# A change to a kernel

A Trainium2 kernel in Tile for eight cores. Each change is traced through the code before it is run; then its result is given, and at the end why.

## The inputs

From the reference program:

~~~python
kernel_name = 'mk_xattn_seq_d1_seqx_r2_40f633'
~~~

The reference program's inputs, by name, type and shape, before any split over the cores:

~~~text
x: bfloat16 [2, 2048, 640]
ctx_2048: bfloat16 [2, 154, 1024]
fside_S_0: bfloat16 [2048]
L0_xattn_W_q: bfloat16 [640, 640]
L0_xattn_W_k: bfloat16 [1024, 640]
L0_xattn_W_v: bfloat16 [1024, 640]
L0_xattn_W_k_ip: bfloat16 [1024, 640]
L0_xattn_W_v_ip: bfloat16 [1024, 640]
L0_xattn_W_out: bfloat16 [640, 640]
L0_xattn_b_out: bfloat16 [640]
~~~

## The kernel

This version passes the check below.

~~~python
from concourse import mybir
import concourse.bass as bass
from concourse.libnrt import PhysicalAddress, get_dma_mask_from_physical, logical_to_physical_core_id
F32 = mybir.dt.float32
BF = mybir.dt.bfloat16
AF = mybir.ActivationFunctionType
ALU = mybir.AluOpType
AX = mybir.AxisListType
ET = mybir.EngineType
EPS2 = 1e-24
LNS = 2.0 ** 20
SCALE = 32 ** -0.5
ZMIN, ZMAX = 1e-6, 1e15
FIRST = {2: (0, 1), 3: (1, 0)}
RNMAX = (EPS2 * LNS) ** -0.5
GROUPS = [list(range(8))]
QUARTER = ("core_b", "hbm")
def input_shard_spec():
    return {
        "x": ("core_a", QUARTER, None),
        "ctx_2048": ("core_a", None, None),
        "fside_S_0": (QUARTER,),
        "L0_xattn_W_k": (None, QUARTER),
        "L0_xattn_W_v": (None, QUARTER),
        "L0_xattn_W_k_ip": (None, QUARTER),
        "L0_xattn_W_v_ip": (None, QUARTER),
    }
def _phys(arm, rank):
    base = arm.logical - arm.logical % 8
    return logical_to_physical_core_id(base + rank, arm.node_id_4, trn_type="TRN2")
def kernel(tc, ins, outs):
    nc = tc.nc
    out = outs[0]
    x = ins["x"].rearrange("b s c -> (b s) c").rearrange("(p k) c -> p k c", k=4)
    ctx = ins["ctx_2048"].rearrange("b t e -> (b t) e")
    out_t = out.rearrange("b s c -> (b s) c").rearrange("(r p k) c -> p r k c", p=128, k=4)
    with (
        tc.sbuf_pool(name="const", bufs=1) as cp,
        tc.sbuf_pool(name="work", bufs=2) as wp,
        tc.sbuf_pool(name="prod", bufs=8) as ep,
        tc.sbuf_pool(name="exact", bufs=1) as fp,
        tc.psum_pool(name="psc", bufs=2) as psc,
        tc.psum_pool(name="pgm", bufs=2) as pgm,
        tc.psum_pool(name="pgl", bufs=1) as pgl,
        tc.psum_pool(name="pvz", bufs=1) as pvz,
        tc.psum_pool(name="pmi", bufs=1) as pmi,
        tc.manual_schedule(engines={ET.PE, ET.Activation, ET.DVE, ET.Pool, ET.SP}),
    ):
        def ct(shape, dt, name):
            return cp.tile(shape, dt, name=name)
        V, A, T, P = nc.vector, nc.scalar, nc.tensor, nc.gpsimd
        ctxm = ct([128, 1024], BF, "ctxm")
        ctxl = ct([26, 1024], BF, "ctxl")
        wk, wv, wki, wvi = (ct([128, 8, 160], BF, n) for n in ("wk", "wv", "wki", "wvi"))
        wq = ct([128, 5, 640], BF, "wq")
        wout = ct([128, 5, 640], BF, "wout")
        xs = ct([128, 4, 640], BF, "xs")
        mask = ct([128, 4], BF, "mask")
        nc.sync.dma_start(out=ctxm[:], in_=ctx[0:128, :])
        nc.scalar.dma_start(out=ctxl[:], in_=ctx[128:154, :])
        wkv = lambda n: ins["L0_xattn_W_" + n].rearrange("(p k) c -> p k c", k=8)
        wq_t = ins["L0_xattn_W_q"].rearrange("(p k) c -> p k c", k=5)
        nc.sync.dma_start(out=wk[:], in_=wkv("k"))
        nc.sync.dma_start(out=wv[:], in_=wkv("v"))
        nc.sync.dma_start(out=xs[:], in_=x)
        nc.sync.dma_start(out=wq[:, :, 0:256], in_=wq_t[:, :, 0:256])
        nc.sync.dma_start(out=wq[:, :, 256:384], in_=wq_t[:, :, 256:384])
        warm = ct([128, 512], BF, "warm")
        V.memset(warm[:], 0.0)
        ident = ct([128, 128], BF, "ident")
        P.memset(ident[:], 0.0)
        P.affine_select(out=ident[:], in_=ident[:], compare_op=ALU.not_equal, fill=1.0,
                        base=0, pattern=[[-1, 128]], channel_multiplier=1)
        ones = ct([128, 1], BF, "ones")
        kbd = ct([128, 5, 128], BF, "kbd")
        kip = ct([128, 5, 16], BF, "kip")
        vipt = ct([128, 480], BF, "vipt")
        gbd = ct([128, 128], BF, "gbd")
        bdv = ct([128, 5, 148], BF, "bdv")
        g2ml = ct([128, 32], BF, "g2ml")
        bdone = ct([128, 4], BF, "bdone")
        vmm = ct([128, 20, 37], BF, "vmm")
        V.memset(ones[:], 1.0)
        ipn = ct([128, 160], BF, "ipn")
        esel = ct([128, 8], BF, "esel")
        for n in range(2):
            V.tensor_tensor(esel[:, 4 * n:4 * n + 4], ident[:, 64 * n + 28:64 * n + 32], ident[:, 64 * n + 60:64 * n + 64], ALU.add)
        for t in (kbd, kip, vipt, gbd, g2ml, bdone):
            V.memset(t[:], 0.0)
        zsel = ct([128, 4], BF, "zsel")
        V.tensor_copy(zsel[:], ident[:, 22:128:32])
        for j in range(4):
            V.memset(bdone[32 * j:32 * j + 22, j:j + 1], 1.0)
            V.memset(gbd[32 * j:32 * j + 22, 32 * j + 22:32 * j + 23], 1.0)
        V.memset(g2ml[:, 22:23], 1.0)
        P.memset(bdv[:], 0.0)
        P.memset(vmm[:, :, 36:37], 1.0)
        for j in range(4):
            P.memset(bdv[32 * j:32 * j + 22, :, 37 * j + 36:37 * j + 37], 1.0)
        A.preload_act_table_set("natural_log_exp_and_others")
        one26 = ct([26, 128], BF, "one26")
        V.memset(one26[:], 1.0)
        sel = ct([22, 4, 32], BF, "sel")
        V.memset(sel[:], 0.0)
        V.tensor_copy(sel[:, :, 0:22], ident[0:22, 0:22].unsqueeze(1).to_broadcast([22, 4, 22]))
        junk = ct([26, 1024], BF, "junk")
        ssq = ct([26, 1], F32, "ssq")
        A.activation(junk[:], ctxl[:], AF.Square, accum_out=ssq[:])
        pw = psc.tile([128, 512], F32, name="sc")
        for _ in range(8):
            T.matmul(pw[:], lhsT=warm[:, 0:128], rhs=warm[:], start=True, stop=True)
        ctxT = ct([128, 8, 154], BF, "ctxT")
        ptm = [p.tile([128, 2, 128], BF, name=n) for p, n in ((psc, "sc"), (pgl, "gl"), (psc, "sc"), (pmi, "mi"))]
        ptl = pgm.tile([128, 8, 26], BF, name="gm")
        for k in range(8):
            T.transpose(ptl[:, k, :], ctxl[:, k::8], ident[0:26, 0:26])
        V.tensor_copy(ctxT[:, :, 128:154], ptl[:])
        for k in range(8):
            T.transpose(ptm[k // 2][:, k % 2, :], ctxm[:, k::8], ident[:])
            if k % 2:
                (A.copy if k % 4 == 3 else V.tensor_copy)(ctxT[:, k - 1:k + 1, 0:128], ptm[k // 2][:])
        kA = ct([128, 150], BF, "kA")
        kB = ct([32, 150], BF, "kB")
        vms = ct([128, 160], BF, "vms")
        vls = ct([22, 160], BF, "vls")
        V.tensor_scalar(ssq[:], ssq[:], EPS2, None, ALU.max)
        rip = ct([26, 1], F32, "rip")
        A.activation(rip[:], ssq[:], AF.Ln, scale=LNS)
        A.activation(rip[:], rip[:], AF.Exp, scale=-0.5)
        rsel = ct([26, 4], BF, "rsel")
        V.tensor_scalar(rsel[:], ident[0:26, 22:26], rip[:], LNS ** 0.5, ALU.mult, ALU.mult)
        pk = pvz.tile([128, 150], F32, name="vza")
        for k in range(8):
            T.matmul(pk[:], lhsT=wk[:, k, 0:128], rhs=ctxT[:, k, 0:150], start=k == 0, stop=k == 7)
        V.tensor_copy(kA[:], pk[:])
        pv = psc.tile([128, 160], F32, name="sc")
        for k in range(8):
            T.matmul(pv[:], lhsT=ctxT[:, k, 0:128], rhs=wv[:, k, :], start=k == 0, stop=k == 7)
        A.copy(vms[:], pv[:])
        p4 = pvz.tile([128, 160], F32, name="vzb")
        for k in range(8):
            for c0, w, lhsT, rhs in ((0, 22, ctxT[:, k, 128:150], wv[:, k, :]), (96, 32, wk[:, k, 128:160], ctxT[:, k, 0:150])):
                T.matmul(p4[c0:c0 + w, 0:rhs.shape[-1]], lhsT=lhsT, rhs=rhs, start=k == 0, stop=k == 7, skip_group_check=True,
                         tile_position=(0, c0))
        V.tensor_copy(vls[:], p4[0:22, :])
        A.copy(kB[:], p4[96:128, 0:150])
        pgx = pgm.tile([22, 26], F32, name="gm")
        for k in range(8):
            T.matmul(pgx[:], lhsT=ctxT[:, k, 128:150], rhs=ctxT[:, k, 128:154], start=k == 0, stop=k == 7)
        prip = pmi.tile([128, 4], F32, name="mi")
        T.matmul(prip[:], lhsT=one26[:], rhs=rsel[:], start=True, stop=True)
        pg = pgm.tile([128, 154], F32, name="gm")
        for k in range(8):
            T.matmul(pg[:], lhsT=ctxT[:, k, 0:128], rhs=ctxT[:, k, 0:154], start=k == 0, stop=k == 7)
        kT = ct([128, 5, 150], BF, "kT")
        kx = ct([128, 5, 8], BF, "kx")
        kxA = ct([128, 8], BF, "kxA")
        kxB = ct([32, 8], BF, "kxB")
        vm4 = ct([128, 640], BF, "vm4")
        vl4 = ct([22, 640], BF, "vl4")
        recv = [ct([128, 8, 640], BF, f"recv{i}") for i in range(4)]
        mine = [ct([128, 640], BF, f"mine{i}") for i in range(4)]
        with tc.collective(replica_groups=GROUPS, shared_outs=[kT[:], kx[:], vm4[:], vl4[:], *[r[:] for r in recv]], sems=14) as cc:
            def exchange(sem, pieces_of):
                for arm in tc.SwitchCoreId([ET.Pool]):
                    r = arm.logical % 8
                    b, q = r // 4, r % 4
                    me = _phys(arm, r)
                    taken = 0
                    transfers = []
                    for q2 in range(4):
                        to = _phys(arm, b * 4 + q2)
                        pa = PhysicalAddress.from_phys(to, node_id=arm.node_id_4)
                        free = get_dma_mask_from_physical(me, to) & ~taken
                        es = [e for e in range(16) if free >> e & 1][:4]
                        assert len(es) == 4
                        m = sum(1 << e for e in es)
                        taken |= m
                        pieces = [([src], [bass.Dst(ap, rid=pa.rid, pnc=pa.pnc, write_sem=sem.sem)]) for src, ap in pieces_of(q)]
                        transfers.append(bass.RemoteDMATransfer(dma_engine_mask=m, pieces=pieces))
                    cc.remote_dma_fused(transfers)
            def head(q, n, t):
                g, j = divmod(5 * q + n, 4)
                return t[32 * j:32 * j + 32, g, :]
            exchange(cc.sems[0], lambda q: [(vms[:], vm4[:, 160 * q:160 * q + 160]), (vls[:], vl4[:, 160 * q:160 * q + 160])]
                     + [(kA[32 * n:32 * n + 32, :] if n < 4 else kB[:], head(q, n, kT)) for n in range(5)])
            P.memset(wq[0:1, 0, 384:385], 0.0)
            nc.sync.dma_start(out=wq[:, :, 384:640], in_=wq_t[:, :, 384:640])
            nc.sync.dma_start(out=wki[:], in_=wkv("k_ip"))
            nc.sync.dma_start(out=wvi[:], in_=wkv("v_ip"))
            nc.sync.dma_start(out=mask[:], in_=ins["fside_S_0"].rearrange("(p k) -> p k", k=4))
            nc.sync.dma_start(out=wout[:], in_=ins["L0_xattn_W_out"].rearrange("(g p) c -> p g c", g=5))
            us = ct([81, 640], BF, "us")
            nc.sync.dma_start(out=us[80:81, :], in_=ins["L0_xattn_b_out"][:].unsqueeze(0))
            cc.wait_inc(cc.sems[0], 16, acquire=[kT[:], vm4[:], vl4[:]])
            xT = ct([128, 5, 512], BF, "xT")
            def xtr(k):
                pool, name = ((psc, "sc"), (psc, "sc"), (pvz, "vza"), (pvz, "vzb"), (pmi, "mi"))[k]
                pt = pool.tile([128, 512], BF, name=name)
                for st in range(4):
                    T.transpose(pt[:, st * 128:(st + 1) * 128], xs[:, st, k::5], ident[:])
                (V.tensor_copy if k % 2 == 0 else A.copy)(xT[:, k, :], pt[:])
            xtr(0)
            gls = ct([22, 26], BF, "gls")
            V.tensor_copy(gls[:], pgx[:])
            xtr(1)
            ripb = ct([128, 4], F32, "ripb")
            V.tensor_copy(ripb[:], prip[:])
            xtr(2)
            gmm = ct([128, 128], BF, "gmm")
            V.tensor_scalar(g2ml[:, 0:22], pg[:, 128:150], 2.0, None, ALU.mult)
            V.tensor_copy(gmm[:], pg[:, 0:128])
            V.tensor_tensor(vmm[:, :, 32:36], pg[:, 150:154].unsqueeze(1).to_broadcast([128, 20, 4]), ripb[:].unsqueeze(1).to_broadcast([128, 20, 4]), ALU.mult)
            xtr(3)
            pr = pgl.tile([128, 26], F32, name="gl")
            T.matmul(pr[:], lhsT=sel[:].rearrange("p a b -> p (a b)"), rhs=gls[:], start=True, stop=True)
            xtr(4)
            qT = ct([128, 5, 512], BF, "qT")
            def qproj(g):
                pq = (pgm if g in (0, 2) else pmi).tile([128, 512], F32, name="gm" if g in (0, 2) else "mi")
                for k in range(5):
                    T.matmul(pq[:], lhsT=wq[:, k, 128 * g:128 * g + 128], rhs=xT[:, k, :], start=k == 0, stop=k == 4)
                V.tensor_copy(qT[:, g, :], pq[:])
            qproj(0)
            for j in range(4):
                R = slice(32 * j, 32 * j + 32)
                P.tensor_copy(kbd[R, :, 32 * j:32 * j + 22], kT[R, :, 128:150])
            P.tensor_copy(vmm[:, :, 0:32], vm4[:].rearrange("p (h d) -> p h d", d=32))
            vlv = vl4[:].rearrange("p (g j d) -> p g j d", j=4, d=32)
            for j in range(4):
                R = slice(32 * j, 32 * j + 32)
                P.tensor_copy(bdv[32 * j:32 * j + 22, :, 37 * j:37 * j + 32], vlv[:, :, j, :])
            def ip_project():
                pn = pmi.tile([128, 160], F32, name="mi")
                for k in range(4):
                    for c in range(4):
                        kk = k + 4 * (c % 2)
                        T.matmul(pn[32 * c:32 * c + 32, :], lhsT=ctxT[:, kk, 122:154], rhs=(wvi if c > 1 else wki)[:, kk, :], start=k == 0,
                                 stop=k == 3, skip_group_check=True, tile_position=(0, 32 * c))
                V.tensor_copy(ipn[:], pn[:])
            def ip_exchange():
                pi = pgm.tile([128, 16], F32, name="gm")
                T.matmul(pi[:, 0:8], lhsT=ipn[:, 0:128], rhs=esel[:], start=True, stop=True, skip_group_check=True)
                T.matmul(pi[0:32, 8:16], lhsT=ipn[:, 128:160], rhs=esel[:], start=False, stop=True, skip_group_check=True)
                V.tensor_copy(kxA[:], pi[:, 0:8])
                V.tensor_copy(kxB[:], pi[0:32, 8:16])
                exchange(cc.sems[13], lambda q: [(kxA[32 * n:32 * n + 32, :] if n < 4 else kxB[:], head(q, n, kx)) for n in range(5)])
                cc.wait_inc(cc.sems[13], 16, acquire=[kx[:]])
                for j in range(4):
                    R = slice(32 * j, 32 * j + 32)
                    P.tensor_copy(kip[R, :, 4 * j:4 * j + 4], kx[R, :, 0:4])
                for j in range(4):
                    R = slice(32 * j, 32 * j + 32)
                    P.tensor_copy(vipt[R].rearrange("p (g c) -> p g c", c=96)[:, :, 4 * j:4 * j + 4], kx[R, :, 4:8])
            maskf = ct([128, 4], F32, "maskf")
            P.tensor_copy(maskf[:], mask[:])
            pipt = [ct([128, 81], BF, f"pip{n}") for n in range(2)]
            for t in pipt:
                P.memset(t[:, 80:81], 1.0)
            def build_us(hf):
                C = slice(320 * hf, 320 * hf + 320)
                pu = (psc if hf else pmi).tile([80, 320], F32, name="sc" if hf else "mi")
                for g in (0, 2, 4, 1, 3):
                    r0 = 32 * (g // 2)
                    r1 = min(r0 + 32, 80)
                    T.matmul(pu[r0:r1, :], lhsT=vipt[:, 80 * g + r0:80 * g + r1], rhs=wout[:, g, C], start=g % 2 == 0, stop=g % 2 == 1 or g == 4,
                             skip_group_check=True, tile_position=(0, r0))
                V.tensor_copy(us[0:80, C], pu[:])
            em = [ct([128, 4, 512], BF, f"em{g}") for g in range(5)]
            eL = ct([128, 5, 512], BF, "eL")
            pL = ct([128, 5, 512], BF, "pL")
            pd0 = [ct([128, 4, 128], BF, f"pd0_{g}") for g in range(5)]
            gb0 = {g: ct([128, 4, 128], BF, f"gb0_{g}") for g in (0, 2)}
            rows = lambda i: slice(128 * i, 128 * i + 128)
            flat = lambda t: t.rearrange("p a b -> p (a b)")
            st_ = [dict() for _ in range(4)]
            def scores(g):
                ts = [pool.tile([128, 512], F32, name=name) for pool, name in ((psc, "sc"), (psc, "sc"), (pvz, "vza"), (pvz, "vzb"))]
                for j, t in enumerate(ts):
                    R = slice(32 * j, 32 * j + 32)
                    T.matmul(t[:], lhsT=kT[R, g, 0:128], rhs=qT[R, g, :], start=True, stop=True)
                for j, t in enumerate(ts):
                    A.activation(em[g][:, j, :], t[:], AF.Exp, scale=SCALE)
            def scores_left(g):
                t = pgm.tile([128, 512], F32, name="gm")
                T.matmul(t[:], lhsT=kbd[:, g, :], rhs=qT[:, g, :], start=True, stop=True)
                A.activation(eL[:, g, :], t[:], AF.Exp, scale=SCALE)
            def gram_left(g):
                gl = pgl.tile([128, 512], F32, name="gl")
                for j in range(4):
                    T.matmul(gl[32 * j:32 * j + 32, :], lhsT=g2ml[:], rhs=em[g][:, j, :], start=True, stop=False, skip_group_check=True)
                T.matmul(gl[:], lhsT=gbd[:], rhs=eL[:, g, :], start=False, stop=True, skip_group_check=True)
                V.tensor_tensor(pL[:, g, :], gl[:], eL[:, g, :], ALU.mult)
            def vz_of(i, g):
                S = st_[i]
                return (S["vza"], g) if g < 3 else (S["vzb"], g - 3)
            def gram_main(i, g, later=False):
                e = em[g][:, :, rows(i)]
                gm = pgm.tile([128, 4, 128], F32, name="gm")
                T.matmul(gm[:], lhsT=gmm[:], rhs=e, start=True, stop=True)
                st_[i]["pd", g] = pd = pd0[g] if i == 0 else ep.tile([128, 4, 128], BF, name="pd")
                if g in (0, 2):
                    gb = gb0[g] if i == 0 else ep.tile([128, 4, 128], BF, name="gb")
                    A.copy(gb[:], gm[:])
                    mult = lambda: P.tensor_tensor(pd[:], gb[:], e, ALU.mult)
                else:
                    mult = lambda: V.tensor_tensor(pd[:], gm[:], e, ALU.mult)
                if later:
                    return mult
                mult()
            def values(i, g):
                S = st_[i]
                if g == 0 and "vza" not in S:
                    S["vza"] = pvz.tile([128, 492], F32, name="vza")
                if g == 3 and "vzb" not in S:
                    S["vzb"] = pvz.tile([128, 428], F32, name="vzb")
                vz, gg = vz_of(i, g)
                ao = 444 if g < 3 else 296
                v = vz[:, 148 * gg:148 * gg + 148]
                T.matmul(v, lhsT=eL[:, g, rows(i)], rhs=bdv[:, g, :], start=gg == 0, stop=False, skip_group_check=True)
                for j in range(4):
                    T.matmul(v[:, 37 * j:37 * j + 37], lhsT=em[g][:, j, rows(i)], rhs=vmm[:, 4 * g + j, :], start=False, stop=True, skip_group_check=True)
                T.matmul(vz[:, ao + 16 * gg:ao + 16 * gg + 16], lhsT=qT[:, g, rows(i)], rhs=kip[:, g, :], start=False, stop=True, skip_group_check=True)
            def s_main(i, g):
                S = st_[i]
                if g == 0:
                    S["S"] = psc.tile([128, 20], F32, name="sc")
                pd = S["pd", g]
                for j in range(4):
                    c = 4 * g + j
                    T.matmul(S["S"][:, c:c + 1], lhsT=pd[:, j, :], rhs=ones[:], start=c == 0, stop=False, skip_group_check=True)
            def s_left(i):
                for g in range(5):
                    T.matmul(st_[i]["S"][:, 4 * g:4 * g + 4], lhsT=pL[:, g, rows(i)], rhs=bdone[:], start=False, stop=True, skip_group_check=True)
            okb = ct([128, 80], BF, "okb")
            def zsums(zs, g):
                for i in range(4):
                    c = 16 * g + 4 * i
                    T.matmul(zs[:, c:c + 4], lhsT=pL[:, g, rows(i)], rhs=zsel[:], start=c == 0, stop=True, skip_group_check=True)
            def zcheck(zs, c0, c1):
                zc = zs[:, c0:c1]
                ok = ct([128, c1 - c0], F32, f"ok{c0}")
                V.tensor_scalar(ok[:], zc, ZMIN, None, ALU.is_ge)
                V.scalar_tensor_tensor(okb[:, c0:c1], zc, ZMAX, ok[:], ALU.is_le, ALU.mult)
            def zcount():
                pc = pmi.tile([1, 80], F32, name="mi")
                T.matmul(pc[:], lhsT=ones[:], rhs=okb[:], start=True, stop=True)
                cnt = ct([1, 1], mybir.dt.int32, "cnt")
                with nc.allow_low_precision(reason="whole numbers up to 10240"):
                    V.tensor_reduce(cnt[:], pc[:], axis=AX.X, op=ALU.add)
                return cnt
            def exact(cnt):
                n_ok = nc.values_load(cnt[:], engines=(ET.PE, ET.Activation, ET.DVE, ET.Pool))
                with tc.If(n_ok < 10240, preferred_fallthrough_block=True):
                    for g in range(5):
                        t = psc.tile([128, 512], F32, name="sc")
                        T.matmul(t[:], lhsT=kbd[:, g, :], rhs=qT[:, g, :], start=True, stop=True)
                        low = fp.tile([128, 512], F32, name="low")
                        V.tensor_copy(low[:], t[:])
                        for j in range(4):
                            R, RL = slice(32 * j, 32 * j + 32), slice(32 * j, 32 * j + 22)
                            t = psc.tile([128, 512], F32, name="sc")
                            T.matmul(t[:], lhsT=kT[R, g, 0:128], rhs=qT[R, g, :], start=True, stop=True)
                            raw, mxa, lft, mxl = (fp.tile([128, 512], F32, name=n) for n in ("raw", "mxa", "lft", "mxl"))
                            V.tensor_copy(raw[:], t[:])
                            P.memset(lft[:], -3e38)
                            P.tensor_copy(lft[0:22], low[RL])
                            P.partition_all_reduce(mxl[:], lft[:], 128, bass.bass_isa.ReduceOp.max)
                            P.partition_all_reduce(mxa[:], raw[:], 128, bass.bass_isa.ReduceOp.max)
                            V.tensor_tensor(mxa[:], mxa[:], mxl[:], ALU.max)
                            V.tensor_tensor(raw[:], raw[:], mxa[:], ALU.subtract)
                            V.tensor_tensor(low[RL], low[RL], mxa[RL], ALU.subtract)
                            A.activation(em[g][:, j, :], raw[:], AF.Exp, scale=SCALE)
                        A.activation(eL[:, g, :], low[:], AF.Exp, scale=SCALE)
                        gram_left(g)
                        gram_main(0, g, later=g == 2)
                        values(0, g)
                    run(norm(0, 0), norm(0, 1))
            def state(i):
                S = st_[i]
                for n, sh, dt in (("zr", [128, 20], F32), ("zr2", [128, 20], F32), ("sn", [128, 20, 4], F32), ("rn", [128, 20], F32),
                                  ("at", [128, 20, 32], BF), ("asb", [128, 20, 4], F32)):
                    S[n] = wp.tile(sh, dt, name=n)
            def norm(i, part):
                S = st_[i]
                vz, h0, nh = (S["vzb"], 12, 8) if part else (S["vza"], 0, 12)
                H = slice(h0, h0 + nh)
                t = vz[:, 0:37 * nh].rearrange("p (h c) -> p h c", c=37)
                zr = S["zr"]
                def over_z(dst, src, w):
                    V.tensor_tensor(dst, src, zr[:, H].unsqueeze(2).to_broadcast([128, nh, w]), ALU.mult)
                return [lambda: V.reciprocal(zr[:, H], t[:, :, 36]),
                        lambda: V.tensor_copy(S["asb"][:, H, :], vz[:, 37 * nh:41 * nh].rearrange("p (h n) -> p h n", n=4)),
                        lambda: V.tensor_tensor(S["zr2"][:, H], zr[:, H], zr[:, H], ALU.mult),
                        lambda: over_z(S["sn"][:, H, :], t[:, :, 32:36], 4),
                        lambda: over_z(S["at"][:, H, :], t[:, :, 0:32], 32)]
            def at_pool(i, part):
                S = st_[i]
                vz, h0, nh = (S["vzb"], 12, 8) if part else (S["vza"], 0, 12)
                H = slice(h0, h0 + nh)
                if not part:
                    S["vs"] = wp.tile([128, 20, 32], F32, name="vs")
                A.copy(S["vs"][:, H, :], vz[:, 0:37 * nh].rearrange("p (h c) -> p h c", c=37)[:, :, 0:32])
                S["atp", part] = lambda: P.tensor_tensor(S["at"][:, H, :], S["vs"][:, H, :], S["zr"][:, H].unsqueeze(2).to_broadcast([128, nh, 32]), ALU.mult)
            def norms(i):
                rn = st_[i]["rn"]
                V.scalar_tensor_tensor(rn[:], st_[i]["S"][:], 1e-30, st_[i]["zr2"][:], ALU.max, ALU.mult)
                A.activation(rn[:], rn[:], AF.Ln, scale=LNS)
                A.activation(rn[:], rn[:], AF.Exp, scale=-0.5)
            def fuse(i):
                S = st_[i]
                f = wp.tile([128, 20, 4], F32, name="f")
                mx = wp.tile([128, 20], F32, name="mx")
                S["pe"] = pe = wp.tile([128, 20, 4], F32, name="pe")
                def last():
                    V.tensor_tensor(f[:], f[:], mx[:].unsqueeze(2).to_broadcast([128, 20, 4]), ALU.subtract)
                    A.activation(pe[:], f[:], AF.Exp, scale=0.5 * LNS ** 0.5)
                return [lambda: V.scalar_tensor_tensor(f[:], S["rn"][:].unsqueeze(2).to_broadcast([128, 20, 4]), RNMAX, S["sn"][:], ALU.min, ALU.mult),
                        lambda: V.scalar_tensor_tensor(f[:], S["asb"][:], 2.0 * SCALE * LNS ** -0.5, f[:], ALU.mult, ALU.add),
                        lambda: V.tensor_reduce(mx[:], f[:], axis=AX.X, op=ALU.max),
                        last]
            def ip_probs(i):
                S = st_[i]
                sm = wp.tile([128, 20], F32, name="sm")
                pip = pipt[i % 2][:, 0:80].rearrange("p (h n) -> p h n", n=4)
                return [lambda: V.tensor_reduce(sm[:], S["pe"][:], axis=AX.X, op=ALU.add),
                        lambda: V.reciprocal(sm[:], sm[:]),
                        lambda: V.scalar_tensor_tensor(pip, S["pe"][:], maskf[:, i:i + 1], sm[:].unsqueeze(2).to_broadcast([128, 20, 4]), ALU.mult, ALU.mult)]
            def run(*lists):
                for k in range(max(map(len, lists))):
                    for ops in lists:
                        if k < len(ops):
                            ops[k]()
            def tr_at(i, g0=0, g1=5):
                S = st_[i]
                pt = psc.tile([128, 5, 128], BF, name="sc")
                atf = flat(S["at"][:])
                for g in range(g0, g1):
                    T.transpose(pt[:, g, :], atf[:, 128 * g:128 * g + 128], ident[:])
                if g0 == 0:
                    S["aT"] = wp.tile([128, 5, 128], BF, name="aT")
                A.copy(S["aT"][:, g0:g1, :], pt[:, g0:g1, :])
            def tr_ip(i):
                S = st_[i]
                pt = psc.tile([81, 128], BF, name="sc")
                T.transpose(pt[:], pipt[i % 2][:], ident[:])
                S["pT"] = pT = wp.tile([81, 128], BF, name="pT")
                A.copy(pT[:], pt[:])
            def direct(i):
                return i > 0
            def residual(i, hf):
                S = st_[i]
                if i == 3:
                    po = (pgm if hf else pvz).tile([128, 320], F32, name="gm" if hf else "vza")
                else:
                    po = (pgl if hf else pmi).tile([128, 320], F32, name="gl" if hf else "mi")
                S["po", hf] = po
                if direct(i):
                    T.matmul(po[:], lhsT=ident[:], rhs=xs[:, i, 320 * hf:320 * hf + 320], start=True, stop=False)
            def outproj(i, hf, g0=0, g1=5):
                S = st_[i]
                for g in range(g0, g1):
                    T.matmul(S["po", hf][:], lhsT=S["aT"][:, g, :], rhs=wout[:, g, 320 * hf:320 * hf + 320], start=g == 0 and not direct(i), stop=False)
            def outproj_ip(i, hf):
                S = st_[i]
                C = slice(320 * hf, 320 * hf + 320)
                po = S["po", hf]
                T.matmul(po[:], lhsT=S["pT"][:], rhs=us[:, C], start=False, stop=True)
                if direct(i):
                    (V.tensor_copy if (i, hf) in ((2, 1), (3, 0)) else A.copy)(mine[i][:, C], po[:])
                else:
                    tmp = wp.tile([128, 320], F32, name="tmp")
                    A.copy(tmp[:], po[:])
                    P.tensor_tensor(mine[i][:, C], tmp[:], xs[:, i, C], ALU.add)
            def send(*blocks):
                for arm in tc.SwitchCoreId([ET.Pool, ET.SP]):
                    r = arm.logical % 8
                    root = _phys(arm, 0)
                    masks = [get_dma_mask_from_physical(_phys(arm, q), root) for q in range(8)]
                    for i in blocks:
                        if i < 2:
                            parts = ((0, 640, 1 + 2 * i),)
                        else:
                            parts = tuple((320 * h, 320 * h + 320, 4 * i - 3 + 2 * n) for n, h in enumerate(FIRST[i]))
                        if r == 0:
                            nc.sync.dma_start(out=out_t[:, 0, i, :], in_=mine[i][:])
                            for c0, c1, n in parts:
                                for far, (q0, q1) in enumerate(((1, 4), (4, 8))):
                                    arrivals = sum(bin(m).count("1") for m in masks[q0:q1])
                                    got = recv[i][:, q0:q1, c0:c1]
                                    cc.wait_inc(cc.sems[n + far], arrivals, acquire=[got])
                                    nc.sync.dma_start(out=out_t[:, q0:q1, i, c0:c1], in_=got)
                        else:
                            pa = PhysicalAddress.from_phys(root, node_id=arm.node_id_4)
                            for c0, c1, n in parts:
                                cc.remote_dma(recv[i][:, r, c0:c1], mine[i][:, c0:c1], remote_sem=cc.sems[n + (r >= 4)], pid=pa.pnc,
                                              routing_id=pa.rid, dma_engine_mask=masks[r])
            def keep_busy(n):
                pw = psc.tile([128, 512], F32, name="sc")
                for _ in range(n):
                    T.matmul(pw[:], lhsT=warm[:, 0:128], rhs=warm[:], start=True, stop=True)
            qproj(1)
            for j in range(4):
                R = slice(32 * j, 32 * j + 32)
                V.tensor_copy(gbd[R, 32 * j:32 * j + 22], pr[R, 0:22])
            for j in range(4):
                R = slice(32 * j, 32 * j + 32)
                V.tensor_tensor(bdv[R, :, 37 * j + 32:37 * j + 36], pr[R, 22:26].unsqueeze(1).to_broadcast([32, 5, 4]), ripb[R].unsqueeze(1).to_broadcast([32, 5, 4]), ALU.mult)
            for g in range(5):
                scores(g)
                if 0 < g < 4:
                    gram_left(g - 1)
                scores_left(g)
                if g == 4:
                    gram_left(3)
                if g < 3:
                    qproj(g + 2)
                if g == 0:
                    ip_project()
                elif g == 1:
                    ip_exchange()
                elif g == 3:
                    build_us(0)
            build_us(1)
            state(0)
            gram_left(4)
            gram_main(0, 0)
            gram_main(0, 1)
            values(0, 0)
            zs = psc.tile([128, 80], F32, name="sc")
            for g in range(5):
                zsums(zs, g)
            zcheck(zs, 0, 80)
            gram_main(0, 3)
            values(0, 1)
            cnt = zcount()
            gram_main(0, 4)
            values(0, 2)
            gram_2 = gram_main(0, 2, later=True)
            values(0, 3)
            values(0, 4)
            exact(cnt)
            run(norm(0, 0))
            run(norm(0, 1))
            gram_2()
            gram_main(1, 0)
            for g in (0, 1, 3):
                s_main(0, g)
            values(1, 0)
            values(1, 1)
            s_main(0, 2)
            for i in range(1, 4):
                p = i - 1
                state(i)
                s_main(p, 4)
                s_left(p)
                norms(p)
                gram_main(i, 1)
                values(i, 2)
                tr_at(p)
                gram_main(i, 2)
                run(fuse(p), norm(i, 0)[:4])
                gram_main(i, 3)
                values(i, 3)
                residual(p, 0)
                if i == 3:
                    break
                outproj(p, 0)
                run(ip_probs(p), norm(i, 0)[4:])
                gram_main(i, 4)
                values(i, 4)
                residual(p, 1)
                outproj(p, 1)
                s_main(i, 0)
                s_main(i, 1)
                values(i + 1, 0)
                tr_ip(p)
                gram_main(i + 1, 0)
                values(i + 1, 1)
                s_main(i, 2)
                s_main(i, 3)
                run(norm(i, 1))
                outproj_ip(p, 0)
                outproj_ip(p, 1)
                send(p)
            at_pool(3, 0)
            st_[3]["atp", 0]()
            outproj(2, 0, 0, 3)
            gram_main(3, 4)
            outproj(2, 0, 3, 5)
            values(3, 4)
            for g in range(5):
                s_main(3, g)
            s_left(3)
            zr, asb, zr2, sn = norm(3, 1)[:4]
            sm, rsm, pip = ip_probs(2)
            run([sm, zr, rsm, zr2, asb])
            at_pool(3, 1)
            st_[3]["atp", 1]()
            norms(3)
            run([pip, sn])
            residual(2, 1)
            outproj(2, 1, 0, 4)
            tr_ip(2)
            outproj(2, 1, 4, 5)
            tr_at(3, 0, 3)
            outproj_ip(2, 0)
            run(fuse(3))
            outproj_ip(2, 1)
            residual(3, 1)
            tr_at(3, 3, 5)
            outproj(3, 1)
            residual(3, 0)
            run(ip_probs(3))
            outproj(3, 0, 0, 3)
            tr_ip(3)
            outproj(3, 0, 3, 4)
            outproj_ip(3, 1)
            outproj(3, 0, 4, 5)
            outproj_ip(3, 0)
            send(2, 3)
~~~

## The check

Each version is built for the chip and then run in the instruction-level simulator with its race detector on. The run must end, and the outputs must be finite and agree with the reference within bounds. A version can fail by a data race, a semaphore race, a deadlock, NaN or inf, wrong values, a read of memory that it has not written, or a refusal by the build. The simulator fills memory that was never written with NaN and refuses most reads of bytes that still belong to an earlier tile. Tile gives a tile its slot at its first write; tiles of one tag take their slots in the order in which the code first writes them, while other ready work may be reordered; a deadlock over slots is found when the kernel is built. The race detector takes semaphore waits and drains, with what follows from them, as order. Queue order serves between TensorE's matmuls and transposes, except in the row-tile case below; on another engine it does not order a compute instruction's write after an earlier compute instruction's read, whatever the distance. It also counts as data races, when nothing orders them, two engines on one PSUM bank and 32-partition quadrant, reads included; two matmuls from different row tiles of one tiling mode into one bank and quadrant; and two Pool instructions in which different Q7 cores both read or both write the same 16 partitions, the cores being counted from each operand's start partition. A wait on an engine's compute instruction covers its earlier compute instructions. Most reads of SBUF or PSUM bytes last written under another tensor's name are refused, padding included.

## Change 1, to the kernel above

~~~diff
--- before.py
+++ after.py
@@ -149,9 +149,6 @@
             T.matmul(pgx[:], lhsT=ctxT[:, k, 128:150], rhs=ctxT[:, k, 128:154], start=k == 0, stop=k == 7)
         prip = pmi.tile([128, 4], F32, name="mi")
         T.matmul(prip[:], lhsT=one26[:], rhs=rsel[:], start=True, stop=True)
-        pg = pgm.tile([128, 154], F32, name="gm")
-        for k in range(8):
-            T.matmul(pg[:], lhsT=ctxT[:, k, 0:128], rhs=ctxT[:, k, 0:154], start=k == 0, stop=k == 7)
         kT = ct([128, 5, 150], BF, "kT")
         kx = ct([128, 5, 8], BF, "kx")
         kxA = ct([128, 8], BF, "kxA")
@@ -207,10 +204,6 @@
             ripb = ct([128, 4], F32, "ripb")
             V.tensor_copy(ripb[:], prip[:])
             xtr(2)
-            gmm = ct([128, 128], BF, "gmm")
-            V.tensor_scalar(g2ml[:, 0:22], pg[:, 128:150], 2.0, None, ALU.mult)
-            V.tensor_copy(gmm[:], pg[:, 0:128])
-            V.tensor_tensor(vmm[:, :, 32:36], pg[:, 150:154].unsqueeze(1).to_broadcast([128, 20, 4]), ripb[:].unsqueeze(1).to_broadcast([128, 20, 4]), ALU.mult)
             xtr(3)
             pr = pgl.tile([128, 26], F32, name="gl")
             T.matmul(pr[:], lhsT=sel[:].rearrange("p a b -> p (a b)"), rhs=gls[:], start=True, stop=True)
@@ -222,6 +215,13 @@
                     T.matmul(pq[:], lhsT=wq[:, k, 128 * g:128 * g + 128], rhs=xT[:, k, :], start=k == 0, stop=k == 4)
                 V.tensor_copy(qT[:, g, :], pq[:])
             qproj(0)
+            pg = pgm.tile([128, 154], F32, name="gm")
+            for k in range(8):
+                T.matmul(pg[:], lhsT=ctxT[:, k, 0:128], rhs=ctxT[:, k, 0:154], start=k == 0, stop=k == 7)
+            gmm = ct([128, 128], BF, "gmm")
+            V.tensor_scalar(g2ml[:, 0:22], pg[:, 128:150], 2.0, None, ALU.mult)
+            V.tensor_copy(gmm[:], pg[:, 0:128])
+            V.tensor_tensor(vmm[:, :, 32:36], pg[:, 150:154].unsqueeze(1).to_broadcast([128, 20, 4]), ripb[:].unsqueeze(1).to_broadcast([128, 20, 4]), ALU.mult)
             for j in range(4):
                 R = slice(32 * j, 32 * j + 32)
                 P.tensor_copy(kbd[R, :, 32 * j:32 * j + 22], kT[R, :, 128:150])
@@ -270,7 +270,7 @@
             eL = ct([128, 5, 512], BF, "eL")
             pL = ct([128, 5, 512], BF, "pL")
             pd0 = [ct([128, 4, 128], BF, f"pd0_{g}") for g in range(5)]
-            gb0 = {g: ct([128, 4, 128], BF, f"gb0_{g}") for g in (0, 2)}
+            gb0 = {g: ct([128, 4, 128], BF, f"gb0_{g}") for g in (0, 1, 2)}
             rows = lambda i: slice(128 * i, 128 * i + 128)
             flat = lambda t: t.rearrange("p a b -> p (a b)")
             st_ = [dict() for _ in range(4)]
@@ -299,7 +299,7 @@
                 gm = pgm.tile([128, 4, 128], F32, name="gm")
                 T.matmul(gm[:], lhsT=gmm[:], rhs=e, start=True, stop=True)
                 st_[i]["pd", g] = pd = pd0[g] if i == 0 else ep.tile([128, 4, 128], BF, name="pd")
-                if g in (0, 2):
+                if g in (0, 2) or (i, g) == (0, 1):
                     gb = gb0[g] if i == 0 else ep.tile([128, 4, 128], BF, name="gb")
                     A.copy(gb[:], gm[:])
                     mult = lambda: P.tensor_tensor(pd[:], gb[:], e, ALU.mult)
@@ -499,25 +499,26 @@
                 pw = psc.tile([128, 512], F32, name="sc")
                 for _ in range(n):
                     T.matmul(pw[:], lhsT=warm[:, 0:128], rhs=warm[:], start=True, stop=True)
-            qproj(1)
-            for j in range(4):
-                R = slice(32 * j, 32 * j + 32)
-                V.tensor_copy(gbd[R, 32 * j:32 * j + 22], pr[R, 0:22])
-            for j in range(4):
-                R = slice(32 * j, 32 * j + 32)
-                V.tensor_tensor(bdv[R, :, 37 * j + 32:37 * j + 36], pr[R, 22:26].unsqueeze(1).to_broadcast([32, 5, 4]), ripb[R].unsqueeze(1).to_broadcast([32, 5, 4]), ALU.mult)
             for g in range(5):
                 scores(g)
+                if g == 1:
+                    ip_project()
                 if 0 < g < 4:
                     gram_left(g - 1)
                 scores_left(g)
                 if g == 4:
                     gram_left(3)
+                if g == 0:
+                    qproj(1)
+                    for j in range(4):
+                        R = slice(32 * j, 32 * j + 32)
+                        V.tensor_copy(gbd[R, 32 * j:32 * j + 22], pr[R, 0:22])
+                    for j in range(4):
+                        R = slice(32 * j, 32 * j + 32)
+                        V.tensor_tensor(bdv[R, :, 37 * j + 32:37 * j + 36], pr[R, 22:26].unsqueeze(1).to_broadcast([32, 5, 4]), ripb[R].unsqueeze(1).to_broadcast([32, 5, 4]), ALU.mult)
                 if g < 3:
                     qproj(g + 2)
-                if g == 0:
-                    ip_project()
-                elif g == 1:
+                if g == 1:
                     ip_exchange()
                 elif g == 3:
                     build_us(0)
@@ -530,11 +531,11 @@
             zs = psc.tile([128, 80], F32, name="sc")
             for g in range(5):
                 zsums(zs, g)
+            gram_main(0, 3)
             zcheck(zs, 0, 80)
-            gram_main(0, 3)
             values(0, 1)
+            gram_main(0, 4)
             cnt = zcount()
-            gram_main(0, 4)
             values(0, 2)
             gram_2 = gram_main(0, 2, later=True)
             values(0, 3)
~~~

### Trace

1. The diff, hunk by hunk.
 - Hunk 1 removes `pg` (tag `gm`, pool `pgm`, 2 slots) and its eight matmuls from their place before the collective block.
 - Hunk 2 removes `gmm` and the three VectorE reads of `pg` (into `g2ml`, `gmm`, `vmm[:, :, 32:36]`) from their place after `xtr(2)`.
 - Hunk 3 puts both groups right after `qproj(0)`.
 - Hunk 4 adds a key 1 to `gb0`: a new tile `gb0_1`, [128, 4, 128] bf16.
 - Hunk 5 sends `gram_main(0, 1)` through a ScalarE copy and a Pool multiply.
 - Hunk 6 moves `qproj(1)` and the `gbd`/`bdv` writes from `pr` into the loop at g=0, after `scores_left(0)`. It moves `ip_project()` to g=1, right after `scores(1)`. Tags `mi`, `gl` and `gm` see new neighbours.
 - Hunk 7 places `gram_main(0, 3)` before `zcheck`, and `gram_main(0, 4)` before `zcount`.

2. Tag `gm` up to the loop. Does the new order of first writes close a cycle? The order was `ptl`, `pgx`, `pg`, `pq0`; it is now `ptl`(slot 0), `pgx`(1), `pq0`(0), `pg`(1). `pq0` needs `ptl` free, whose only reader is `V.tensor_copy(ctxT[:, :, 128:154], ptl[:])`, far earlier. `pg` needs `pgx` free, whose reader is `V.tensor_copy(gls[:], pgx[:])`, placed after `xtr(0)`, ahead of the new matmuls. Neither release depends on later TensorE work. No cycle.

3. Tag `gm` in the loop. g=0: `scores_left(0)` takes slot 0 after `V.tensor_copy(qT[:, g, :], pq[:])`; `qproj(2)` takes slot 1 after the last `pg` read, the `vmm` multiply. g=1: `scores_left(1)` takes slot 0 once ScalarE's Exp for g=0 is done, and `pi` of `ip_exchange` takes slot 1 after the copy of `qproj(2)`. g=2: `scores_left(2)` follows the Exp of g=1, and g=3 follows the reads of `pi` by the `kxA`/`kxB` copies. g=4 follows the Exp of g=2. Each releasing reader is already ahead in its queue.

4. Who consumes what `pg` feeds? `g2ml[:, 0:22]` is first read in `gram_left(0)` at g=1. `gmm` is first read in `gram_main(0, 0)` after the loop, and `vmm` in `values(0, 0)`. All three writes are traced after `qproj(0)`, before those reads. `g2ml` column 22 and its zeros were set in the preamble. `ripb` is copied from `prip` after `xtr(1)`, still ahead of the multiply that uses it. `gmm` remains bound before `gram_main` is called.

5. `vmm` has two writers, VectorE for columns 32:36 and Pool for 0:32 and 36. Could moving the VectorE write race? The bytes are disjoint, and neither reads the other's columns. The `pg` operand is the multiply's only PSUM tensor; `ripb` is in SBUF from partition 0. The Trainium skill lets a VectorE instruction take at most one PSUM tensor input, which this keeps.

6. `pr` and tag `gl` (1 slot). `pr` is written before `xtr(4)`. Its readers, four `gbd` copies and four `bdv` multiplies, are now traced at g=0, after `scores_left(0)`. The next `gl` tile is that of `gram_left(0)` at g=1, guarded by `0 < g < 4`. So all eight reads precede the tile that takes the slot. They wait only for `pr` and `ripb`, both early. No slot deadlock.

7. Is `gbd` complete before it is read? `gram_left(0)` has `lhsT=gbd[:]` at g=1, behind the four writes at g=0. `bdv[..., 37 * j + 32:37 * j + 36]` is needed first by `values(0, 0)` after the loop. Pool's `bdv` copies cover columns 37j to 37j+31, disjoint again; its `P.memset(bdv[:], 0.0)` over all columns and the preset of column 36 stand earlier, in the preamble. Closed by the `if g == 0:` body.

8. Tag `mi` (1 slot). Order: `ptm[3]`, `prip`, `xtr(4)`, `qproj(1)` at g=0, `pn` at g=1, `qproj(3)` at g=1, `qproj(4)` at g=2, `build_us(0)` at g=3, then `pc`. `pn` waits for `qproj(1)`'s VectorE copy, queued at g=0. `qproj(3)` waits for `V.tensor_copy(ipn[:], pn[:])`, queued just before `gram_left(0)`'s multiply. Each holder is evacuated by an earlier instruction.

9. Does `scores(1)` see `qT[:, 1, :]`? `qproj(1)` is at g=0, before `scores(1)`. `scores(0)` and `scores_left(0)` need only `qT[:, 0, :]`. For g=2, 3, 4, `qproj(g + 2)` at g=0, 1, 2 supplies the slices, as its condition `g < 3` says.

10. `ip_project` in g=1: its operands are `ctxT`, `wki` and `wvi`, untouched by the move. The four column tiles write quadrants 0 to 3 of one bank with `start=k == 0` each. The Trainium skill says the zero region is per bank and written quadrant, so the four groups do not clear one another. They are column tiles, not row tiles, and `scores(1)`'s row tiles write four other banks (sc, sc, vza, vzb). `ipn` is written before `ip_exchange()` at the end of g=1 reads it.

11. Pool's blocking wait on `cc.sems[13]`: does any core now need Pool before its send? The send needs `kxA`/`kxB`, hence `pi`, `ipn`, `pn`, `qproj(1)`, `xT`, and in TensorE order `scores(1)`, `gram_left(0)`, `scores_left(1)` and `qproj(3)`. `scores_left` needs Pool's `kbd` copies, queued before the exchange. No peer's kx arrival is required before its own send, and the count of 16 is unchanged.

12. New path for `gram_main(0, 1)`: `if g in (0, 2) or (i, g) == (0, 1)` picks `gb0[1]`, which exists in `(0, 1, 2)`. `A.copy(gb[:], gm[:])` reads PSUM from ScalarE and writes all 512 bf16 elements to SBUF. Pool then reads `gb` and `em[1]`, both SBUF, and writes `pd0[1]`. The Trainium skill bars GpSimd from PSUM; no Pool operand is in PSUM. For i>0 and g=1 the old VectorE path stays, so `ep` tag `gb` has the same allocations. Growth is 1 KiB per partition; a sum of const about 148,000 bytes, work 16,832, prod 16,384 and exact 10,240 gives about 191,000, well under about 208 KiB.

13. Pool core ownership: `gb0_1`, `em[1]` and `pd0[1]` all start at partition 0 across 128, so each core keeps its own 16 partitions. Does `exact` conflict? Inside the `If`, `gram_main(0, 1)` runs again on the same `gb0[1]` and `pd0[1]`; the rewrite of `em[1]` must follow Pool's earlier read, a dependency Tile records by tile access. The multiply is immediate (`later` is false for g=1), so none is left outside.

14. Rounding: `gb` rounds the Gram product to bf16 before the multiply for one more group in block 0. Groups 0 and 2 already have this rounding in every block, and `pd` is bf16 anyway. The sum feeds a norm, so the effect stays near the existing error.

15. Hunk 7: `gram_main(0, 3)` takes the `gm` slot released by ScalarE's copy for (0, 0), `gram_main(0, 4)` the one released by the (0, 1) copy, and `gram_main(0, 2)` the one released by VectorE's multiply for (0, 3). `zs` (tag `sc`) is still read by `zcheck` before another `sc` tile is written: in between only `gm` is used. `okb` is filled in all 80 columns before `zcount`, and `cnt` precedes `exact(cnt)`. `values(0, 1)` touches only `vza`. Closed.

16. Weighing: no fault was met. The riskiest new access is the late `pr` reads on the single `gl` slot, closed by their place at `if g == 0:` before `gram_left(0)`; next is the Pool read of `gb0[1]`, closed by the `A.copy` that fills it. The forecast is that the version passes.

Verdict before the run: it passes the check (chance of passing: 91 in 100).

### Result

The version passed the check.

## Why change 1 passed

A near version deadlocked:

~~~text
concourse.bass_interp.DeadlockException: Deadlock detected!
Tile gl_984 (needed by I-985, InstMatmult from kernel.py::291) is waiting for a slot of tag 'gl' (without tag= or offset=, a tile's tag is its name) of pool 'pgl' (bufs=1); all of that tag's slots are held by gl_857.
If the tiles on a line above must be live at the same time, raise bufs= for their tag or give some of them another tag.
Core 0, ins I-986, InstMatmult from kernel.py::291 deadlocked waiting for instruction I-985, InstMatmult from kernel.py::291 to start in instruction I-986
[cut]
~~~

From that version to this one:

~~~diff
--- before.py
+++ after.py
@@ -511,10 +511,10 @@
                 if g == 0:
                     qproj(1)
-                for j in range(4):
-                    R = slice(32 * j, 32 * j + 32)
-                    V.tensor_copy(gbd[R, 32 * j:32 * j + 22], pr[R, 0:22])
-                for j in range(4):
-                    R = slice(32 * j, 32 * j + 32)
-                    V.tensor_tensor(bdv[R, :, 37 * j + 32:37 * j + 36], pr[R, 22:26].unsqueeze(1).to_broadcast([32, 5, 4]), ripb[R].unsqueeze(1).to_broadcast([32, 5, 4]), ALU.mult)
+                    for j in range(4):
+                        R = slice(32 * j, 32 * j + 32)
+                        V.tensor_copy(gbd[R, 32 * j:32 * j + 22], pr[R, 0:22])
+                    for j in range(4):
+                        R = slice(32 * j, 32 * j + 32)
+                        V.tensor_tensor(bdv[R, :, 37 * j + 32:37 * j + 36], pr[R, 22:26].unsqueeze(1).to_broadcast([32, 5, 4]), ripb[R].unsqueeze(1).to_broadcast([32, 5, 4]), ALU.mult)
                 if g < 3:
                     qproj(g + 2)
~~~

The easiest thing to break was the single slot of `pgl` (`bufs=1`). `pr` takes it before `xtr(4)`, and `gram_left` asks for a new `gl` tile first at g=1, through `if 0 < g < 4`. Change 1 moves the eight reads of `pr` (four `gbd` copies, four `bdv` multiplies) into the loop, so they must all come before that point. They stand under `if g == 0:`, and g=0 calls no `gram_left`, so `pr` has no reader left when `gram_left(0)` takes the slot.

The near version had the two `for j` loops outside that `if`, so they ran in every trip. At g=1 `gram_left(0)` then came first and needed the slot, while `pr` still had readers traced after it. The `gbd` copies among those readers rewrite `gbd`, which `gram_left(0)` reads through `lhsT=gbd[:]`, so they could not go ahead of it. The message says that `gl_984` waits for the one slot held by `gl_857`; likely `gl_857` is `pr` and `gl_984` is the tile of `gram_left(0)`.

The rule comes from the message and from Tile's releases: a slot is freed only after all accessors of its tile. The other moved tiles keep their readers ahead of the next tile of their tag.

On a chip. No chip run of this version is shown, and a pass in the simulator leaves that open.

The trace in hindsight. The forecast was right. Step 6 decided it, by placing the eight `pr` reads at g=0 ahead of `gram_left(0)`, and step 16 named the same line.

Step 6 is false in "They wait only for `pr` and `ripb`": the `bdv` multiplies also write after `P.memset(bdv[:], 0.0)` on Pool, and the `gbd` copies after the memset of `gbd`. Both stand earlier, so the finding holds.

Step 11 is false in "Pool's blocking wait on `cc.sems[13]`": `cc.wait_inc` by default only declares a count and holds no engine; the Pool copies that read `kx` wait for it.

The pass settles the rounding in step 14 for the test's inputs, and that the tiles summed in step 12 fit.

To carry over. When reads of a tile from a one-slot pool move into a loop that later allocates the same tag, check that every trip's reads come before the next tile of that tag, and check the indentation of the guard that limits them to one trip.
